# State-space mixer followed by a top-3 mixture of experts, sixteen batches

A Trainium2 kernel in raw Bass, and a series of changes to it. Each change is traced through the code, then its result is given.

The kernel runs a gated state-space mixer and then a mixture of 12 experts on each of 16 batches of 512 tokens. `mixer_alone` prepares most of the weights and the first mixer, `body` interleaves the mixer of one batch with the experts of the batch before it, and `mixture_alone` finishes the last experts. Each of the five queues `PE`, `DVE`, `AC`, `PO` and `SP` gets its own stream, and only semaphores order one stream against another. Most weights arrive by DMA in staging buffers that borrow space from working buffers, and are then split into a rounded `hi` part and a remainder `lo`, so that `mm3` can multiply in three passes. The expert weights form 24 tiles; the last eight are staged through five late slots, of which slot 0 is `Gh[0]`.

## The inputs

The reference program's inputs, by name, type and shape:

~~~text
L0_attn_x: float32 [16, 512, 128]
L0_attn_Wz: float32 [128, 256]
L0_attn_Win: float32 [128, 648]
L0_attn_Wzg: float32 [256, 512]
L0_attn_Wout: float32 [512, 128]
L0_attn_dt_bias: float32 [8]
L0_attn_A_log: float32 [8]
L0_attn_D_param: float32 [8]
L0_ffn_P_w: float32 [64, 128]
L0_ffn_U1: float32 [12, 64]
L0_ffn_U2: float32 [12, 64]
L0_ffn_U3: float32 [12, 64]
L0_ffn_W1: float32 [12, 512, 128]
L0_ffn_W2: float32 [12, 128, 512]
L0_ffn_b2: float32 [12, 128]
~~~

## The kernel

This version passes the check below. Parts that the changes do not touch are left out, as marked.

~~~python
from contextlib import ExitStack
import numpy as np
import concourse.bass as bass
from concourse import mybir
F32 = mybir.dt.float32
F32R = mybir.dt.float32r
I32 = mybir.dt.int32
U32 = mybir.dt.uint32
ALU = mybir.AluOpType
ACT = mybir.ActivationFunctionType
AX = mybir.AxisListType
P = 128
D = 128
NB, T = 16, 512
NC = T // P
H, HD, NS = 8, 64, 64
NQ = H // 2
DI = H * HD
DZ = 2 * D
NK = DZ // P
E, TOPK = 12, 3
HID = 512
NH = HID // P
NG = E * D // T
EG = E // NG
NR = 3
WCOLS = 32
B2ROW = E * NC
LN_EPS = 1e-5
LOG_EXP = "natural_log_exp_and_others"
MIX_USES = (
# ... lines 32 to 39 left out
MIX_USE = {u[0]: n for n, u in enumerate(MIX_USES)}
NX = 2
class Batch:
# ... lines 43 to 46 left out
    def index(self):
        if self.reg is None:
            return self.off
        return self.reg + self.off if self.off else self.reg
class Product:
    def __init__(self, sem, name, n, step=1):
        self.sem, self.name, self.n, self.step = sem, name, n, step
        self.done = 0
def layer_program(nc, x, Wz, Win, Wzg, Wout, dt_bias, A_log, D_param, P_w, U1T, U2T, U3T, W1T, W2T, b2, out):
    ctx = ExitStack()
    with ctx:
        def sb(name, shape, dt=F32):
            return ctx.enter_context(nc.sbuf_tensor(name, shape, dt))
# ... lines 60 to 62 left out
        wz_hi, wz_lo = sb("wz_hi", [P, DZ], F32R), sb("wz_lo", [P, DZ], F32R)
        wx_hi, wx_lo = sb("wx_hi", [P, DI], F32R), sb("wx_lo", [P, DI], F32R)
        wzg_hi, wzg_lo = sb("wzg_hi", [P, NK, DI], F32R), sb("wzg_lo", [P, NK, DI], F32R)
        wbdt = sb("wbdt", [P, NS + H])
        wout = sb("wout", [P, NQ, D])
        router = sb("router", [P, NR * E])
        b2_sb = sb("b2_sb", [P, NC, D])
# ... lines 70 to 77 left out
        BT, CT = sb("BT", [P, T]), sb("CT", [P, T])
        B_tok = sb("B_tok", [P, NC, NS])
        Xd = sb("Xd", [P, NC, DI])
        Gm = sb("Gm", [P, NC, P])
        Gh = [sb(f"Gh{n}", [P, NC, P]) for n in range(2)]
        Wt = sb("Wt", [P, 2, 2 * T])
        S, St = sb("S", [P, NC - 1, NQ * HD]), sb("St", [P, NQ * HD])
        pw, ut = S[0:P_w.shape[0], 0, 0:D], S[0:P_w.shape[0], 0, D:2 * D]
        ctd = sb("ctd", [P, 2, T - P])
        dA_t, cum_t = sb("dA_t", [P, P]), sb("cum_t", [P, P])
        seg_b = [sb(f"seg_b{n}", [P, T]) for n in range(2)]
        zg = sb("zg", [P, NQ, T])
        dt_s = sb("dt_s", [P, 6, NC * H])
        delta, a_rows = sb("delta", [P, NC, H]), sb("a_rows", [P, H, NC])
        a = a_rows[:, :, :].rearrange("p h c -> p c h")
        a_hi, a_lo = sb("a_hi", [P, NC, H], F32R), sb("a_lo", [P, NC, H], F32R)
        ends = sb("ends", [P, (NC - 1) * H])
        total = sb("total", [P, NC * NQ])
        silu = Wt[:, 0, :].rearrange("p (k t) -> p k t", k=NK)
        strict = zg[:, 0, 0:P]
        Xde = Wt[:, :, :].rearrange("p a b -> p (a b)")[:, 0:(NC - 1) * DI].rearrange("p (c n) -> p c n", c=NC - 1)
        rows = sb("rows", [P, P])
        row_b = [sb(f"row_b{n}", [P, T]) for n in range(2)]
        dw_dram = nc.dram_tensor("dw_rows", (E, T), F32, kind="Internal").ap()
        dA_dram = nc.dram_tensor("dA_rows", (H, T), F32, kind="Internal").ap()
        cum_dram = nc.dram_tensor("cum_rows", (H, T), F32, kind="Internal").ap()
# ... lines 104 to 118 left out
        xb = [ctx.enter_context(nc.psum_tensor(f"mix_bank{n}", [P, T], F32)) for n in range(NX)]
        hb = [ctx.enter_context(nc.psum_tensor(f"exp_bank{n}", [P, T], F32)) for n in range(NH)]
        rb = ctx.enter_context(nc.psum_tensor("turn_bank", [P, T], F32))
        unit = ctx.enter_context(nc.psum_tensor("unit_bank", [P, T], F32))
        prods = {}
        def product(name, n, step=1):
            prods[name] = Product(ctx.enter_context(nc.semaphore(name)), name, n, step)
        for name, n in dict(
            ps_xT=1, xT=1, xT_lo=1, ps_dtB=1, dt_raw=1, dt_v=15, dt_s=2, dt_q=1, a_split=1, ps_BC=1, BC=1,
            ps_z=NK, tanh=NK, silu=NK, silu_hi=NK, silu_lo=NK, ps_X=NC, Xd=NC, ps_zg=NQ, zg=NQ,
            ps_dA=1, dA=1, ecum=1, ps_G=1, Gm=1, ps_ends=1, ends=1, end_dt=1, Xde=NC - 1,
            ps_st=2, state=NC - 1, st_tmp=NC - 2, ctd=NQ, scan=H, G_dt=H, G_skip=H, W=H,
            ps_yq=NQ, gated=NQ, ps_out=1, v=1,
            ln1_v=7, ln1_s=2, x1=1, ps_x1T=1, x1T=1, ps_lg=1, lg=1, rt_v=8, rt_s=1, dw=1, ps_dwT=1, dwT=1,
            xw=E, xw_hi=E, xw_lo=E, ps_h=E - 1, ps_h_full=NH, gelu=NH,
# ... lines 134 to 141 left out
        for n in range(2):
            product(f"row_in{n}", E // 2, 16)
            product(f"seg_in{n}", H // 2, 16)
            product(f"ctd_in{n}", NQ, 16)
        sems = {n: ctx.enter_context(nc.semaphore("set_" + n)) for n in
                ("win", "wz", "wzg", "wbdt", "small", "decay_par", "ring0", "ring1", "ring2", "ring3",
                 "late0", "late1", "late2", "late3", "late4", "b2_in", "x_first", "w_hi", "w_lo0", "w_lo1",
                 "ident", "masks", "cast", "chain", "alog", "neg_a", "ps_r", "router", "pad", "zero")}
        waited = {}
        def wait(eng, name, b, k=None):
            p = prods[name]
            v = b.off * p.n * p.step + (p.n if k is None else k) * p.step
            seen = waited.setdefault(id(eng), {})
            if (b.reg is None and v <= 0) or seen.get(name, -10**9) >= v:
                return
            seen[name] = v
            eng.wait_ge(p.sem, v if b.reg is None else b.reg * (p.n * p.step) + v)
            if eng is SP:
                alone(SP)
# ... lines 161 to 170 left out
        def mm3(ps, pairs, start=True, stop=True, before=lambda j: None):
            last = None
            n = len(pairs)
            for j, (s_hi, s_lo, m_hi, m_lo) in enumerate(pairs):
                before(j)
                nc.tensor.matmul(ps, s_hi, m_hi, start=start and j == 0, stop=False)
                nc.tensor.matmul(ps, s_hi, m_lo, start=False, stop=False)
                last = nc.tensor.matmul(ps, s_lo, m_hi, start=False, stop=stop and j == n - 1)
            return last
        def mix_bank(b, use):
            n = MIX_USE[use]
            if n >= NX:
                before, owner = n - NX, b
            else:
                before, owner = max(m for m in range(len(MIX_USES)) if m % NX == n), b.prev()
            name, reader, k = MIX_USES[before]
            if name == "dwT":
                owner = owner.prev()
                if owner.reg is None and owner.off == 0:
                    name, reader, k = MIX_USES[MIX_USE["lg"] - NX]
            wait(nc.tensor, reader, owner, k)
            return xb[n % NX]
        def first(b):
            return b.reg is None and b.off == 0
        def bank_of(use):
            return xb[MIX_USE[use] % NX]
        tok = lambda c: slice(c * P, (c + 1) * P)
        PE, DVE, AC, PO, SP = nc.tensor, nc.vector, nc.scalar, nc.gpsimd, nc.sync
        NCAST = 7
        mix_stage = Xd[:, :, :].rearrange("p c n -> p (c n)")
        st_win, st_wz = mix_stage[:, 0:648], mix_stage[:, 648:904]
        st_wzg = Wt[:, 1, :].rearrange("p (k n) -> p k n", k=NK)
        def round_rest(n, src, hi, lo, scale=None):
            if scale is None:
                DVE.tensor_copy(hi, src).then_inc(sems["chain"], 1)
            DVE.wait_ge(sems["chain"], n)
            if scale is None:
                DVE.tensor_tensor(lo, src, hi.bitcast(F32), ALU.subtract).then_inc(sems["cast"], 1)
            else:
                DVE.scalar_tensor_tensor(lo, src, scale, hi.bitcast(F32), ALU.mult, ALU.subtract).then_inc(sems["cast"], 1)
        def setup(eng):
            if eng is SP:
                SP.dma_start(x_in[:, :, :], x[0].rearrange("(c p) d -> p c d", p=P)).then_inc(prods["x_in"].sem, 16)
                SP.dma_start(st_win, Win[:, :]).then_inc(sems["win"], 16)
                SP.dma_start(st_wz, Wz[:, :]).then_inc(sems["wz"], 16)
                SP.dma_start(bias_b[:, :], dt_bias.partition_broadcast(P)).then_inc(sems["decay_par"], 16)
                SP.dma_start(neg_a[:, :], A_log.partition_broadcast(P)).then_inc(sems["decay_par"], 16)
                SP.dma_start(d_b[:, :], D_param.partition_broadcast(P)).then_inc(sems["decay_par"], 16)
                SP.dma_start(st_wzg, Wzg.rearrange("(k p) n -> p k n", p=P)).then_inc(sems["wzg"], 16)
                SP.wait_ge(sems["pad"], 6)
                SP.dma_start(dA_dram.rearrange("h (c t) -> (h c) t", t=P), cum_t[0:H * NC, :]).then_inc(sems["zero"], 16)
                SP.dma_start(pw, P_w[:, :]).then_inc(sems["small"], 16)
                for r, u in enumerate((U1T, U2T, U3T)):
                    SP.dma_start(ut[:, r * E:(r + 1) * E], u[:, :]).then_inc(sems["small"], 16)
                load_w(SP, range(RING))
                SP.dma_start(wout[:, :, :], Wout.rearrange("(q p) n -> p q n", p=P)).then_inc(sems["small"], 16)
            if eng is PO:
# ... lines 228 to 237 left out
                for m in (upper[:, :], strict):
                    PO.memset(m, 1.0).then_inc(sems["masks"], 1)
                PO.memset(dwpad[:, :, :], 0.0).then_inc(sems["masks"], 1)
                PO.iota(iota_i[:, :], pattern=[[1, E]], base=0, channel_multiplier=0).then_inc(sems["masks"], 1)
                PO.wait_ge(sems["masks"], 4)
                PO.affine_select(out=upper[:, :], in_=upper[:, :], compare_op=ALU.is_ge, fill=0.0, base=0,
                                 pattern=[[1, P]], channel_multiplier=-1).then_inc(sems["masks"], 1)
                PO.affine_select(out=strict, in_=strict, compare_op=ALU.is_gt, fill=0.0, base=0,
                                 pattern=[[-1, P]], channel_multiplier=1).then_inc(sems["masks"], 1)
            if eng is DVE:
                DVE.wait_ge(sems["win"], 16)
                DVE.wait_ge(sems["pad"], 1)
                round_rest(1, st_win[:, 0:2 * NS], wbc_hi[:, :], wbc_lo[:, :])
                DVE.tensor_copy(wbdt[:, 0:NS], st_win[:, 0:NS]).then_inc(sems["wbdt"], 1)
                DVE.tensor_copy(wbdt[:, NS:NS + H], st_win[:, 2 * NS:2 * NS + H]).then_inc(sems["wbdt"], 1)
            if eng is PE:
                PE.wait_ge(sems["ident"], 2)
            if eng is AC:
                AC.preload_act_table_set(LOG_EXP)
                AC.wait_ge(sems["pad"], 6)
        def setup_z(eng):
            if eng is DVE:
                DVE.wait_ge(sems["wz"], 16)
                round_rest(2, st_wz, wz_hi[:, :], wz_lo[:, :])
                round_rest(3, st_win[:, 2 * NS + H:], wx_hi[:, :], wx_lo[:, :])
            if eng is PE:
                PE.wait_ge(sems["cast"], 1)
                PE.wait_ge(sems["wbdt"], 2)
        def setup_zg(eng):
            if eng is AC:
                AC.wait_ge(sems["wzg"], 16)
                AC.activation(wzg_hi[:, :, :], st_wzg, ACT.Copy, scale=0.5).then_inc(sems["chain"], 1)
            if eng is DVE:
                DVE.wait_ge(sems["masks"], 6)
                DVE.wait_ge(sems["ident"], 2)
                DVE.tensor_copy(strict_r[:, :], strict).then_inc(sems["cast"], 1)
                DVE.tensor_copy(iota_e[:, :], iota_i[:, :]).then_inc(sems["cast"], 1)
                DVE.tensor_copy(unit[:, :], ident4[:, :]).then_inc(sems["cast"], 1)
                round_rest(4, st_wzg, wzg_hi[:, :, :], wzg_lo[:, :, :], 0.5)
                DVE.wait_ge(sems["cast"], NCAST)
                DVE.wait_ge(sems["decay_par"], 48)
        NW, RING, LATE = 2 * E, 4, 4
        N1, NV = 16, 8
        late_slot = (0, 1, 2, 3, 0, 1, 4, 0)
        late_stage = [Gh[0][:, :, :].rearrange("p c t -> p (c t)"),
# ... lines 283 to 290 left out
        def w_stage(k):
            if k < N1:
                return fbuf[:, k % RING, :], sems[f"ring{k % RING}"], 16 * (k // RING + 1)
            slot = late_slot[k - N1]
            return late_stage[slot], sems[f"late{slot}"], 16 * late_slot[:k - N1 + 1].count(slot)
        def w_before(k):
            if k < N1:
                return k - RING
            same = [j for j in range(N1, k) if late_slot[j - N1] == late_slot[k - N1]]
            return same[-1] if same else -1
        def on_dve(k):
            return k < NV and k % 2 == 1
        def rests(k):
            return (k + 1) // 2 if on_dve(k) else (k // 2 + 1 if k < NV else k - NV // 2 + 1)
        def load_w(eng, ks):
            for k in ks:
                at, landed, n = w_stage(k)
                if eng is SP:
                    old = w_before(k)
                    if old >= 0:
                        SP.wait_ge(sems["w_hi"], old + 1)
                        SP.wait_ge(sems["w_lo1" if on_dve(old) else "w_lo0"], rests(old))
                        SP.wait_ge(landed, n - 16)
                    SP.dma_start(at, w_tile(k)[0]).then_inc(landed, 16)
        def split_w(eng, ks):
            for k in ks:
                _, hi, lo = w_tile(k)
                at, landed, n = w_stage(k)
                if eng is AC:
                    AC.wait_ge(landed, n)
                    AC.copy(hi, at).then_inc(sems["w_hi"], 1)
                if eng is (DVE if on_dve(k) else PO):
                    eng.wait_ge(sems["w_hi"], k + 1)
                    eng.tensor_tensor(lo, at, hi.bitcast(F32), ALU.subtract).then_inc(sems["w_lo1" if on_dve(k) else "w_lo0"], 1)
                if k + RING < N1:
                    load_w(eng, [k + RING])
        def load_b2(eng):
            if eng is SP:
# ... lines 329 to 334 left out
        def late_over(eng):
            if eng is SP:
                SP.wait_ge(sems["w_lo0"], rests(N1 + LATE - 1))
        def first_weights_ready(eng):
            if eng in (PE, DVE, AC):
                eng.wait_ge(sems["w_lo0"], rests(N1 - 1))
                eng.wait_ge(sems["w_lo1"], rests(NV - 1))
                eng.wait_ge(sems["w_hi"], N1)
        def second_weights_ready(eng):
            if eng is PE:
                PE.wait_ge(sems["b2_in"], 16 * NC)
            if eng in (PE, AC, DVE):
                eng.wait_ge(sems["w_lo0"], rests(NW - 1))
        def neg_a_ready(eng):
            if eng is AC:
# ... lines 350 to 364 left out
        def mix_x(eng, b, early=False):
            if eng is PE:
                if early:
                    PE.wait_ge(sems["x_first"], 16)
                else:
                    wait(PE, "x_in", b)
                xs = acc if early else x_in
                ps = mix_bank(b, "xT")
                for c in range(NC):
# ... lines 374 to 384 left out
        def mix_dt(eng, b):
# ... lines 386 to 394 left out
            if eng is AC:
# ... lines 396 to 399 left out
                sig("dt_raw", AC.copy(delta[:, :, :], ps[:, :, NS:NS + H]))
        def mix_step(eng, b):
            e, u, den, one, m, q = (dt_s[:, n, :] for n in range(6))
            flat = delta[:, :, :].rearrange("p c h -> p (c h)")
            if eng is AC:
                AC.preload_act_table_set(LOG_EXP)
                wait(AC, "dt_v", b, 4)
                sig("dt_s", AC.activation(e, e, ACT.Exp))
                wait(AC, "dt_v", b, 5)
                sig("dt_s", AC.activation(m, u, ACT.Ln))
            if eng is DVE:
                wait(DVE, "dt_v", b, 8)
                sig("dt_q", DVE.reciprocal(q, den))
            if eng is PO:
                n = [0]
                def step(ins):
                    link(PO, "dt_v", b, ins, n)
                    alone(PO)
                wait(PO, "dt_raw", b)
                step(PO.tensor_tensor(delta[:, :, :], delta[:, :, :], bias_b[:, :].unsqueeze(1).to_broadcast([P, NC, H]),
                                      ALU.add))
                step(PO.tensor_scalar(e, flat, 0.0, None, ALU.min))
                step(PO.tensor_scalar(flat, flat, 0.0, None, ALU.max))
                step(PO.tensor_tensor(e, e, flat, ALU.subtract))
                wait(PO, "dt_s", b, 1)
                alone(PO)
                step(PO.tensor_scalar(u, e, 1.0, None, ALU.add))
                step(PO.tensor_scalar(den, u, -1.0, None, ALU.add))
                step(PO.tensor_scalar(one, den, 0.0, None, ALU.is_equal))
                step(PO.tensor_tensor(den, den, one, ALU.add))
                wait(PO, "dt_q", b)
                step(PO.tensor_tensor(q, q, e, ALU.mult))
                wait(PO, "dt_s", b, 2)
                step(PO.tensor_tensor(q, q, m, ALU.mult))
                step(PO.tensor_tensor(one, one, e, ALU.mult))
                step(PO.tensor_tensor(q, q, one, ALU.add))
                step(PO.tensor_tensor(flat, flat, q, ALU.add))
                wait(PO, "ps_ends", b.prev())
                wait(PO, "ps_dA", b.prev())
                step(PO.tensor_tensor(a, delta[:, :, :], neg_a[:, :].unsqueeze(1).to_broadcast([P, NC, H]), ALU.mult))
                step(PO.tensor_copy(a_hi[:, :, :], a))
                sig("a_split", PO.tensor_tensor(a_lo[:, :, :], a, a_hi[:, :, :].bitcast(F32), ALU.subtract))
# ... lines 442 to 458 left out
        def x_rows(b):
            return x[b.index()].rearrange("(c p) d -> p c d", p=P) if b.reg is None else \
                x[bass.ds(b.index(), 1), :, :].rearrange("o (c p) d -> p (o c) d", p=P)
        def out_rows(b):
            return out[b.index()].rearrange("(c p) d -> p c d", p=P) if b.reg is None else \
                out[bass.ds(b.index(), 1), :, :].rearrange("o (c p) d -> p (o c) d", p=P)
        def mix_z(eng, b):
            for k in range(NK):
                if eng is PE:
                    wait(PE, "xT_lo", b)
                    ps = mix_bank(b, f"z{k}")
                    w = slice(k * P, (k + 1) * P)
                    sig("ps_z", mm3(ps[:, :], [(wz_hi[:, w], wz_lo[:, w], xT_hi[:, :], xT_lo[:, :])]))
                if eng is AC:
                    wait(AC, "ps_z", b, k + 1)
                    wait(AC, "ps_yq", b.prev())
                    sig("tanh", AC.activation(silu[:, k, :], bank_of(f"z{k}")[:, :], ACT.Tanh, scale=0.5))
                if eng is DVE:
                    wait(DVE, "tanh", b, k + 1)
                    sig("silu", DVE.scalar_tensor_tensor(silu[:, k, :], silu[:, k, :], 1.0, bank_of(f"z{k}")[:, :],
                                                         ALU.add, ALU.mult))
        def mix_silu_split(eng, b):
            for k in range(NK):
                if eng is AC:
                    wait(AC, "silu", b, k + 1)
                    wait(AC, "ps_y", b.prev().prev())
                    sig("silu_hi", AC.copy(sp_hi[:, k, :], silu[:, k, :]))
                if eng is PO:
                    wait(PO, "silu_hi", b, k + 1)
                    sig("silu_lo", PO.tensor_tensor(sp_lo[:, k, :], silu[:, k, :], sp_hi[:, k, :].bitcast(F32),
                                                    ALU.subtract))
        def mix_X(eng, b, cs):
            for c in cs:
                if eng is PE:
                    ps = mix_bank(b, f"X{c}")
                    sig("ps_X", mm3(ps[:, :], [(xT_hi[:, tok(c)], xT_lo[:, tok(c)], wx_hi[:, :], wx_lo[:, :])]))
                if eng is DVE:
                    wait(DVE, "ps_X", b, c + 1)
                    wait(DVE, "ps_yq", b.prev())
                    sig("Xd", DVE.tensor_copy(Xd[:, c, :], bank_of(f"X{c}")[:, :]))
# ... lines 499 to 540 left out
        def start_row(b, q):
            wait(SP, "ps_yq", b if q >= 2 else b.prev(), q - 1 if q >= 2 else None)
            for j in range(2):
                sig(f"ctd_in{q % 2}", SP.dma_start(ctd[j * NS:(j + 1) * NS, q % 2, :],
                                                   cum_dram[2 * q + j, P:T].partition_broadcast(NS)))
        def mix_scores(eng, b):
            if eng is PE:
                wait(PE, "BC", b)
                ps = mix_bank(b, "G")
                for c in range(NC):
                    last = PE.matmul(ps[:, tok(c)], BT[:, tok(c)], CT[:, tok(c)], start=True, stop=True)
                sig("ps_G", last)
            if eng is AC:
                wait(AC, "ps_G", b)
                wait(AC, "G_dt", b.prev())
                sig("Gm", AC.copy(Gm[:, :, :].rearrange("p c t -> p (c t)"), bank_of("G")[:, :]))
# ... lines 557 to 587 left out
        def mix_states(eng, b):
            N = NQ * HD
            place = (("st01", 0, 1), ("st01", N, 1), ("st2", 0, 2))
            if eng is PE:
                for c, (use, at, _) in enumerate(place):
                    if c != 1:
                        wait(PE, "Xde", b, 2 if c == 0 else 3)
                        ps = mix_bank(b, use)
                    xv = Xde[:, c, :].rearrange("p (q j n) -> p j q n", j=2, n=HD)
                    for j in range(2):
                        last = PE.matmul(ps[j * NS:(j + 1) * NS, at:at + N].rearrange("p (q n) -> p q n", n=HD),
                                         B_tok[:, c, :], xv[:, j], start=True, stop=True)
                    if c > 0:
                        sig("ps_st", last)
            if eng is DVE:
                for c, (use, at, k) in enumerate(place):
                    ps = bank_of(use)[:, at:at + N]
                    wait(DVE, "ps_st", b, k)
                    wait(DVE, "ps_yq", b.prev())
                    if c == 0:
                        sig("state", DVE.tensor_copy(S[:, 0, :], ps))
                    else:
                        wait(DVE, "state", b, c)
                        sig("st_tmp", DVE.tensor_tensor(
                            St[:, :].rearrange("p (q n) -> p q n", n=HD), S[:, c - 1, :].rearrange("p (q n) -> p q n", n=HD),
                            total[:, c * NQ:(c + 1) * NQ].unsqueeze(2).to_broadcast([P, NQ, HD]), ALU.mult))
                        wait(DVE, "st_tmp", b, c)
                        sig("state", DVE.tensor_tensor(S[:, c, :], St[:, :], ps, ALU.add))
        def mix_score_step(eng, b, h):
            G = Gh[h % 2]
            if eng is AC:
                wait(AC, "Gm", b)
                if h >= 2:
                    wait(AC, "W", b, h - 1)
                else:
                    wait(AC, "W", b.prev())
                for c in range(NC):
                    last = AC.activation(G[:, c, :], Gm[:, c, :], ACT.Copy, scale=delta[:, c, h:h + 1])
                sig("G_dt", last)
        def mix_score_skip(eng, b, h):
            G = Gh[h % 2]
            if eng is DVE:
                wait(DVE, "G_dt", b, h + 1)
                flat = G[:, :, :].rearrange("p c t -> p (c t)")
                sig("G_skip", DVE.scalar_tensor_tensor(flat, unit[:, :], d_b[:, h:h + 1], flat, ALU.mult, ALU.add))
        def mix_decay(eng, b, h):
            q, j = divmod(h, 2)
            W = Wt[:, q % 2, j * T:(j + 1) * T]
            if eng is DVE:
                wait(DVE, f"seg_in{h % 2}", b, h // 2 + 1)
                wait(DVE, "ps_st", b)
                if q >= 2:
                    wait(DVE, "ps_yq", b, q - 1)
                sig("scan", DVE.tensor_tensor_scan(W, seg_b[h % 2][:, :], unit[:, :], 0.0, ALU.mult, ALU.add))
            if eng is SP and h + 2 < H:
                wait(SP, "scan", b, h + 1)
                seg_row(b, h + 2)
            if eng is PO:
                wait(PO, "scan", b, h + 1)
                wait(PO, "G_skip", b, h + 1)
                sig("W", PO.tensor_tensor(W, W, Gh[h % 2][:, :, :].rearrange("p c t -> p (c t)"), ALU.mult))
        def mix_from_start(eng, b, q):
            if eng is DVE:
                wait(DVE, f"ctd_in{q % 2}", b, 2 * (q // 2 + 1))
                wait(DVE, "BC", b)
                sig("ctd", DVE.tensor_tensor(ctd[:, q % 2, :], ctd[:, q % 2, :], CT[:, P:T], ALU.mult))
        def mix_y(eng, b, q):
            if eng is PE:
                ps = mix_bank(b, f"y{q}")
                wait(PE, "W", b, 2 * q + 2)
                for c in range(NC):
                    for j in range(2):
                        h = 2 * q + j
                        at = j * T + c * P
                        PE.matmul(ps[j * HD:(j + 1) * HD, tok(c)], Xd[:, c, h * HD:(h + 1) * HD],
                                  Wt[:, q % 2, at:at + P], start=(c == 0), stop=False)
                wait(PE, "state", b)
                wait(PE, "ctd", b, q + 1)
                alone(PE)
                for c in range(1, NC):
                    for j in range(2):
                        n = slice(j * NS, (j + 1) * NS)
                        last = PE.matmul(ps[j * HD:(j + 1) * HD, tok(c)], S[n, c - 1, q * HD:(q + 1) * HD],
                                         ctd[n, q % 2, (c - 1) * P:c * P],
                                         start=False, stop=c == NC - 1)
                sig("ps_yq", last)
            if eng is SP and q + 2 < NQ:
                start_row(b, q + 2)
            if eng is DVE:
                wait(DVE, "ps_yq", b, q + 1)
                wait(DVE, "zg", b, q + 1)
                sig("gated", DVE.tensor_tensor(zg[:, q, :], bank_of(f"y{q}")[:, :], zg[:, q, :], ALU.mult))
# ... lines 680 to 763 left out
        def route_weights(eng, b):
            NGR = NC * NR
# ... lines 766 to 801 left out
        def route_rows(eng, b):
            if eng is PE:
                wait(PE, "lg", b)
                wait(PE, "dwr", b)
                alone(PE)
                ps = hb[1] if first(b) else mix_bank(Batch(b.reg, b.off + 1), "dwT")
                alone(PE)
                sig("ps_dwT", PE.transpose(ps[:, 0:P], dwpad[:, :, :].rearrange("p e c -> p (e c)"), ident[:, :]))
            if eng is AC:
                wait(AC, "ps_dwT", b)
                wait(AC, "ps_b2", b.prev())
                wait(AC, "dw_out", b.prev())
                sig("dwT", AC.copy(rows[:, :], (hb[1] if first(b) else bank_of("dwT"))[:, 0:P]))
            if eng is SP:
                wait(SP, "dwT", b)
# ... lines 817 to 821 left out
        def expert_weight(b, e):
            sig(f"row_in{e % 2}", SP.dma_start(row_b[e % 2][:, :], dw_dram[e].partition_broadcast(P)))
        def expert_prep(eng, b, e):
            expert_row(eng, b, e)
            expert_split(eng, b, e)
        def expert_row(eng, b, e):
            if eng is DVE:
# ... lines 829 to 833 left out
                sig("xw", DVE.tensor_tensor(wide[e % 2], rb[:, :], row_b[e % 2][:, :], ALU.mult))
            if eng is SP and e + 2 < E:
                wait(SP, "xw", b, e + 1)
                expert_weight(b, e + 2)
        def expert_split(eng, b, e):
            at = (e + 2) % NH
            if eng is AC:
                wait(AC, "xw", b, e + 1)
                wait(AC, "ps_y", b.prev())
                if e >= 4:
                    wait(AC, "ps_h", b, e - 3)
                elif e >= 2 and (b.reg is not None or b.off < NB - 1):
                    wait(AC, "ps_zg", Batch(b.reg, b.off + 1))
                sig("xw_hi", AC.copy(sp_hi[:, at, :], wide[e % 2]))
            if eng is PO:
                wait(PO, "xw_hi", b, e + 1)
                sig("xw_lo", PO.tensor_tensor(sp_lo[:, at, :], wide[e % 2], sp_hi[:, at, :].bitcast(F32), ALU.subtract))
        def expert_in(eng, b, e):
            if eng is PE:
                at = (e + 2) % NH
                if e == 0:
                    wait(PE, "comb", b.prev())
                wait(PE, "xw_lo", b, e + 1)
                for hc in range(NH):
                    w = slice(hc * P, (hc + 1) * P)
                    last = mm3(hb[hc][:, :], [(w1_hi[:, e, w], w1_lo[:, e, w], sp_hi[:, at, :], sp_lo[:, at, :])],
                               start=(e == 0), stop=(e == E - 1))
                    if e == E - 1:
                        sig("ps_h_full", last)
                if e < E - 1:
                    sig("ps_h", last)
        def expert_gelu(eng, b):
            for k in range(NH):
                g = wide[k % 2]
                if eng is AC:
                    wait(AC, "ps_h_full", b, k + 1)
                    if k >= 2:
                        wait(AC, "gelu_hi", b, k - 1)
                        wait(AC, ("gelu_lo", "gelu_lo_v")[k % 2], b, k // 2)
                    else:
                        wait(AC, "xw_hi", b)
                        wait(AC, "xw_lo", b)
                    sig("gelu", AC.activation(g, hb[k][:, :], ACT.Gelu))
                lo = (sp_lo[:, k, :], g, sp_hi[:, k, :].bitcast(F32), ALU.subtract)
                if eng is DVE:
# ... lines 879 to 881 left out
                    if k % 2:
                        wait(DVE, "gelu_hi", b, k + 1)
                        sig("gelu_lo_v", DVE.tensor_tensor(*lo))
                if eng is PO and k % 2 == 0:
                    wait(PO, "gelu_hi", b, k + 1)
                    sig("gelu_lo", PO.tensor_tensor(*lo))
# ... lines 888 to 898 left out
        def expert_out(eng, b, c, gs=range(NG)):
            per = E + 1
            for g in gs:
                m = c * NG + g
                if eng is PE:
                    if m < NH:
                        wait(PE, "gelu", b, m + 1)
                    else:
                        before = m - NH
                        wait(PE, "comb", b, before // NG * per + (before % NG + 1) * EG)
# ... lines 909 to 914 left out
                if eng is DVE:
                    wait(DVE, "ps_y", b, m + 1)
                    for s in range(EG):
# ... lines 918 to 922 left out
                        if e == 1:
                            sig("comb", DVE.tensor_scalar(dst, ps, w, None, ALU.mult))
                        else:
                            sig("comb", DVE.scalar_tensor_tensor(dst, ps, w, dst, ALU.mult, ALU.add))
            if eng is DVE and NG - 1 in gs:
                wait(DVE, "comb", b, (c + 1) * per - 1)
                sig("comb", DVE.tensor_tensor(acc[:, c, :], acc[:, c, :], acc_odd[:, :], ALU.add))
# ... lines 930 to 941 left out
        def experts(eng, b, es, ahead):
            for e in es:
                while ahead[0] <= min(e + 2, E - 1):
                    expert_prep(eng, b, ahead[0])
                    ahead[0] += 1
                expert_in(eng, b, e)
        def body(eng, b, front_next, norm_before=True):
            p, nxt = b.prev(), Batch(b.reg, b.off + 1)
            ahead = [4]
            if norm_before:
                expert_split(eng, p, 0)
                mix_scores(eng, b)
                mix_silu_split(eng, b)
                mix_rates(eng, b)
                mix_ends(eng, b)
            elif eng is PE:
                wait(PE, "lg", p)
                wait(PE, "dwT", p)
            if norm_before:
                expert_prep(eng, p, 1)
            expert_in(eng, p, 0)
            if norm_before:
                mix_X(eng, b, [2])
                expert_norm_stats(eng, p.prev())
                mix_zg(eng, b)
                mix_X(eng, b, [3])
                norm_root(eng, p.prev(), "ln2")
            expert_prep(eng, p, 2)
            expert_in(eng, p, 1)
            expert_prep(eng, p, 3)
            if norm_before:
                mix_states(eng, b)
            else:
                split_w(eng, range(N1 + LATE, NW - 1))
                load_w(eng, [NW - 1])
                split_w(eng, [NW - 1])
                if eng is AC:
                    AC.wait_ge(sems["w_lo0"], rests(NW - 1))
            mix_score_step(eng, b, 0)
            experts(eng, p, [2], ahead)
            mix_score_skip(eng, b, 0)
            mix_decay(eng, b, 0)
            mix_score_step(eng, b, 1)
            e = 3
            for q in range(NQ):
                mix_from_start(eng, b, q)
                experts(eng, p, [e], ahead)
                mix_score_skip(eng, b, 2 * q + 1)
                mix_decay(eng, b, 2 * q + 1)
                if q < NQ - 1:
                    mix_score_step(eng, b, 2 * q + 2)
                if q > 0:
                    mix_y(eng, b, q - 1)
                experts(eng, p, [e + 1], ahead)
                if q == NQ - 1 and norm_before:
                    expert_norm(eng, p.prev())
                e += 2
                if q < NQ - 1:
                    mix_score_skip(eng, b, 2 * q + 2)
                    mix_decay(eng, b, 2 * q + 2)
                    mix_score_step(eng, b, 2 * q + 3)
            experts(eng, p, range(e, E), ahead)
            mix_y(eng, b, NQ - 1)
            expert_gelu(eng, p)
            if not norm_before:
                second_weights_ready(eng)
            expert_b2(eng, p)
# ... lines 1009 to 1018 left out
            if front_next:
                mix_x(eng, nxt)
            expert_out(eng, p, 2, range(1, NG))
            route_rows(eng, b)
            if front_next:
                mix_bc(eng, nxt)
                mix_dt(eng, nxt)
            expert_out(eng, p, 3, range(0, 1))
            if front_next:
                mix_z(eng, nxt)
                mix_step(eng, nxt)
            expert_out(eng, p, 3, range(1, NG - 1))
            expert_row(eng, b, 0)
            if front_next:
                mix_X(eng, nxt, [0, 1])
            expert_out(eng, p, 3, range(NG - 1, NG))
        def mixer_alone(eng, b):
            mix_x(eng, b)
            setup_z(eng)
            neg_a_ready(eng)
            mix_bc(eng, b)
            mix_dt(eng, b)
            if eng is PE:
                PE.wait_ge(sems["cast"], 3)
            mix_z(eng, b)
            if eng is not DVE:
                setup_zg(eng)
                mix_step(eng, b)
            mix_silu_split(eng, b)
            mix_X(eng, b, range(2))
            if eng is DVE:
                setup_zg(eng)
                mix_step(eng, b)
            mix_scores(eng, b)
            split_w(eng, range(0, 2))
            if eng is PE:
                PE.wait_ge(sems["masks"], 6)
                PE.wait_ge(sems["cast"], NCAST)
            if eng in (SP, DVE):
                eng.wait_ge(sems["zero"], 16)
            mix_rates(eng, b)
            mix_ends(eng, b)
            mix_X(eng, b, [2])
            split_w(eng, range(2, 4))
            mix_zg(eng, b)
            mix_X(eng, b, [3])
            router_product(eng)
            mix_score_step(eng, b, 0)
            mix_score_step(eng, b, 1)
            mix_score_skip(eng, b, 0)
            mix_score_skip(eng, b, 1)
            mix_states(eng, b)
            mix_decay(eng, b, 0)
            split_w(eng, range(4, 8))
            nxt = Batch(None, 1)
            k = 8
            for q in range(NQ):
                mix_from_start(eng, b, q)
                if q > 0:
                    mix_score_skip(eng, b, 2 * q + 1)
                mix_decay(eng, b, 2 * q + 1)
                if q > 0:
                    mix_y(eng, b, q - 1)
                if q < NQ - 1:
                    mix_score_step(eng, b, 2 * q + 2)
                split_w(eng, [k])
                if q < NQ - 1:
                    mix_score_skip(eng, b, 2 * q + 2)
                    mix_decay(eng, b, 2 * q + 2)
                    mix_score_step(eng, b, 2 * q + 3)
                    split_w(eng, [k + 1])
                k += 2
            mix_y(eng, b, NQ - 1)
            split_w(eng, [k - 1])
            if eng is SP:
                SP.dma_start(acc[:, :, :], x_rows(nxt)).then_inc(sems["x_first"], 16)
            late_free(eng)
            load_w(eng, range(N1, N1 + LATE))
            load_b2(eng)
            mix_out(eng, b)
            if eng is PE:
                PE.wait_ge(sems["router"], 1)
            first_weights_ready(eng)
            if eng is not DVE:
                mix_x(eng, nxt, True)
            route_stats(eng, b)
            if eng is DVE:
                mix_x(eng, nxt, True)
            mix_bc(eng, nxt)
            mix_dt(eng, nxt)
            if eng is not DVE:
                mix_step(eng, nxt)
            route_scale(eng, b)
            if eng is DVE:
                mix_step(eng, nxt)
            mix_load_next(eng, b)
            route_transpose(eng, b)
            route_logits(eng, b)
            split_w(eng, range(N1, N1 + LATE))
            if eng is SP:
                wait(SP, "ps_xT", nxt)
            load_w(eng, range(N1 + LATE, NW - 1))
            if eng is not DVE:
                mix_z(eng, nxt)
            route_weights(eng, b)
            route_rows(eng, b)
            if eng is DVE:
                mix_z(eng, nxt)
            mix_silu_split(eng, nxt)
            mix_X(eng, nxt, [0, 1])
            mix_scores(eng, nxt)
            late_over(eng)
            mix_rates(eng, nxt)
            mix_ends(eng, nxt)
            mix_X(eng, nxt, [2])
            expert_row(eng, b, 0)
            expert_split(eng, b, 0)
            mix_zg(eng, nxt)
            mix_X(eng, nxt, [3])
            expert_prep(eng, b, 1)
            mix_states(eng, nxt)
        def mixture_alone(eng, b):
            ahead = [4]
            expert_split(eng, b, 0)
            expert_prep(eng, b, 1)
            expert_in(eng, b, 0)
            expert_prep(eng, b, 2)
            expert_in(eng, b, 1)
            expert_prep(eng, b, 3)
            experts(eng, b, [2, 3], ahead)
            expert_norm_stats(eng, b.prev())
            if eng is AC:
                AC.preload_act_table_set(LOG_EXP)
            norm_root(eng, b.prev(), "ln2")
            experts(eng, b, [4, 5], ahead)
            expert_norm(eng, b.prev())
            experts(eng, b, range(6, E), ahead)
            expert_gelu(eng, b)
            expert_b2(eng, b)
            for c in range(NC):
                expert_out(eng, b, c)
            expert_norm_stats(eng, b)
            if eng is AC:
                AC.preload_act_table_set(LOG_EXP)
            norm_root(eng, b, "ln2")
            expert_norm(eng, b)
        def program(eng):
            waited[id(eng)] = {}
            setup(eng)
            mixer_alone(eng, Batch(None, 0))
            body(eng, Batch(None, 1), True, norm_before=False)
            waited[id(eng)] = {}
            with eng.Fori(2, NB - 1) as i:
# ... lines 1172 to 1194 left out
        for p in prods.values():
            written = 3 if p.name != "x_in" else 2
            assert p.done % p.n == 0 and p.done // p.n >= written, (p.name, p.done, p.n)
def kernel(L0_attn_x, L0_attn_Wz, L0_attn_Win, L0_attn_Wzg, L0_attn_Wout, L0_attn_dt_bias, L0_attn_A_log,
           L0_attn_D_param, L0_ffn_P_w, L0_ffn_U1, L0_ffn_U2, L0_ffn_U3, L0_ffn_W1, L0_ffn_W2, L0_ffn_b2):
# ... lines 1200 to 1212 left out
    aps = [nc.dram_tensor("in_" + k, v.shape, mybir.dt.from_np(v.dtype), kind="ExternalInput").ap() for k, v in arrays.items()]
    res = nc.dram_tensor("result", (NB, T, D), F32, kind="ExternalOutput").ap()
# ... lines 1215 to 1218 left out
~~~

## The check

Each version is built for the chip and then run in the instruction-level simulator with its race detector on. The run must end, and the outputs must be finite and agree with the reference within bounds. A version can fail by a data race (a PSUM bank conflict among them), a semaphore race, a deadlock, NaN or inf, wrong values, a read of memory that it has not written, or a refusal by the build. The simulator fills memory that was never written with NaN and refuses most reads of bytes that still belong to an earlier tile.

## Change 1, to the kernel above

~~~diff
--- before.py
+++ after.py
@@ -199,7 +199,7 @@
         NCAST = 7
         mix_stage = Xd[:, :, :].rearrange("p c n -> p (c n)")
         st_win, st_wz = mix_stage[:, 0:648], mix_stage[:, 648:904]
-        st_wzg = Wt[:, 1, :].rearrange("p (k n) -> p k n", k=NK)
+        st_wzg = mix_stage[:, 904:904 + NK * DI].rearrange("p (k n) -> p k n", k=NK)
         def round_rest(n, src, hi, lo, scale=None):
             if scale is None:
                 DVE.tensor_copy(hi, src).then_inc(sems["chain"], 1)
@@ -253,7 +253,6 @@
             if eng is PE:
                 PE.wait_ge(sems["ident"], 2)
             if eng is AC:
-                AC.preload_act_table_set(LOG_EXP)
                 AC.wait_ge(sems["pad"], 6)
         def setup_z(eng):
             if eng is DVE:
@@ -957,8 +956,9 @@
             elif eng is PE:
                 wait(PE, "lg", p)
                 wait(PE, "dwT", p)
-            if norm_before:
-                expert_prep(eng, p, 1)
+            if not norm_before and eng is AC:
+                AC.wait_ge(sems["w_lo0"], rests(NW - 1))
+            expert_prep(eng, p, 1)
             expert_in(eng, p, 0)
             if norm_before:
                 mix_X(eng, b, [2])
@@ -1041,14 +1041,10 @@
             if eng is PE:
                 PE.wait_ge(sems["cast"], 3)
             mix_z(eng, b)
-            if eng is not DVE:
-                setup_zg(eng)
-                mix_step(eng, b)
+            setup_zg(eng)
+            mix_step(eng, b)
             mix_silu_split(eng, b)
             mix_X(eng, b, range(2))
-            if eng is DVE:
-                setup_zg(eng)
-                mix_step(eng, b)
             mix_scores(eng, b)
             split_w(eng, range(0, 2))
             if eng is PE:
@@ -1065,31 +1061,26 @@
             router_product(eng)
             mix_score_step(eng, b, 0)
             mix_score_step(eng, b, 1)
+            mix_states(eng, b)
             mix_score_skip(eng, b, 0)
-            mix_score_skip(eng, b, 1)
-            mix_states(eng, b)
             mix_decay(eng, b, 0)
             split_w(eng, range(4, 8))
             nxt = Batch(None, 1)
             k = 8
             for q in range(NQ):
                 mix_from_start(eng, b, q)
-                if q > 0:
-                    mix_score_skip(eng, b, 2 * q + 1)
+                mix_score_skip(eng, b, 2 * q + 1)
                 mix_decay(eng, b, 2 * q + 1)
-                if q > 0:
-                    mix_y(eng, b, q - 1)
                 if q < NQ - 1:
                     mix_score_step(eng, b, 2 * q + 2)
-                split_w(eng, [k])
-                if q < NQ - 1:
+                    split_w(eng, range(k, k + 2))
+                    k += 2
                     mix_score_skip(eng, b, 2 * q + 2)
                     mix_decay(eng, b, 2 * q + 2)
                     mix_score_step(eng, b, 2 * q + 3)
-                    split_w(eng, [k + 1])
-                k += 2
-            mix_y(eng, b, NQ - 1)
-            split_w(eng, [k - 1])
+                else:
+                    split_w(eng, range(k, N1))
+                mix_y(eng, b, q)
             if eng is SP:
                 SP.dma_start(acc[:, :, :], x_rows(nxt)).then_inc(sems["x_first"], 16)
             late_free(eng)
@@ -1106,11 +1097,7 @@
                 mix_x(eng, nxt, True)
             mix_bc(eng, nxt)
             mix_dt(eng, nxt)
-            if eng is not DVE:
-                mix_step(eng, nxt)
             route_scale(eng, b)
-            if eng is DVE:
-                mix_step(eng, nxt)
             mix_load_next(eng, b)
             route_transpose(eng, b)
             route_logits(eng, b)
@@ -1124,6 +1111,7 @@
             route_rows(eng, b)
             if eng is DVE:
                 mix_z(eng, nxt)
+            mix_step(eng, nxt)
             mix_silu_split(eng, nxt)
             mix_X(eng, nxt, [0, 1])
             mix_scores(eng, nxt)
@@ -1135,8 +1123,10 @@
             expert_split(eng, b, 0)
             mix_zg(eng, nxt)
             mix_X(eng, nxt, [3])
-            expert_prep(eng, b, 1)
+            split_w(eng, range(N1 + LATE, NW - 1))
             mix_states(eng, nxt)
+            load_w(eng, [NW - 1])
+            split_w(eng, [NW - 1])
         def mixture_alone(eng, b):
             ahead = [4]
             expert_split(eng, b, 0)
~~~

The change stages `st_wzg` in `Xd`, drops a table preload, reorders `mixer_alone`, adds late weight splits at its end, and moves `expert_prep(eng, p, 1)` into `body`. Two things are to be checked: whether each late tile is loaded and split once, while its staging buffer is free, across `mixer_alone` and `body`, and whether `st_wzg` is fully read before `mix_X` overwrites it.

`mixer_alone` now ends with `split_w(eng, range(N1 + LATE, NW - 1))`, `load_w(eng, [NW - 1])` and `split_w(eng, [NW - 1])`, and the `else` branch of `body` still holds the same three calls. Weight tiles 20 to 23 are split twice and 23 is loaded twice. The first pass already brings `w_lo0` to `rests(23)` = 20.

After the second pass `AC` again waits for `w_lo0` at 20, which is met. The waits inside `mix_score_step(eng, b, 0)` are on `Gm` and on `W` of batch 0. None covers the second copy of tile 23 out of slot 0, which is `Gh[0]`, so the write of `Gh[0]` races with that read. `PO`'s second subtraction from `Gh[0]` is equally uncovered and sits on another engine, so a chip can be harmed too. The repeated split of tile 20 also takes tile 23's bytes from `Gh[0]`; that shows only when outputs are compared, after the race.

`setup_zg` now precedes `mix_X` on every engine, and `DVE` waits there for `chain` at 4 and `cast` at 7, so `st_wzg` is read in time.

Verdict: it fails with a data race.

Result: the version failed with a data race.

~~~text
RaceCondition: Single-core race (core 0)
WRITE(Gh0) without proper synchronization with prior op READ(Gh0) which is Activation instruction #116, but this WRITE is only synchronized with Activation instructions through #110.
Prior Instruction I-4729 : ACT TensorCopy wait:S[set_late0]>=48 out=[dt.float32r@w2_hi_set+5632:[[6144, 128], [1, 512]]] in=[dt.float32@Gh0_set:[[512, 128], [1, 512]]]  update:S[set_w_hi]++1
Current Instruction I-4733 : ACT Activation wait:S[W]>=8 out=[dt.float32@Gh0_set:[[512, 128], [1, 128]]] in=[dt.float32@Gm_set:[[512, 128], [1, 128]], 0, dt.float32@delta_set:[[32, 128], [1, 1]], 0] func=ActivationFunctionType.Copy 
~~~

## Change 2, to the kernel above

~~~diff
--- before.py
+++ after.py
@@ -199,7 +199,7 @@
         NCAST = 7
         mix_stage = Xd[:, :, :].rearrange("p c n -> p (c n)")
         st_win, st_wz = mix_stage[:, 0:648], mix_stage[:, 648:904]
-        st_wzg = Wt[:, 1, :].rearrange("p (k n) -> p k n", k=NK)
+        st_wzg = mix_stage[:, 904:904 + NK * DI].rearrange("p (k n) -> p k n", k=NK)
         def round_rest(n, src, hi, lo, scale=None):
             if scale is None:
                 DVE.tensor_copy(hi, src).then_inc(sems["chain"], 1)
@@ -253,7 +253,6 @@
             if eng is PE:
                 PE.wait_ge(sems["ident"], 2)
             if eng is AC:
-                AC.preload_act_table_set(LOG_EXP)
                 AC.wait_ge(sems["pad"], 6)
         def setup_z(eng):
             if eng is DVE:
@@ -957,8 +956,9 @@
             elif eng is PE:
                 wait(PE, "lg", p)
                 wait(PE, "dwT", p)
-            if norm_before:
-                expert_prep(eng, p, 1)
+            if not norm_before and eng is AC:
+                AC.wait_ge(sems["w_lo0"], rests(NW - 1))
+            expert_prep(eng, p, 1)
             expert_in(eng, p, 0)
             if norm_before:
                 mix_X(eng, b, [2])
@@ -971,12 +971,6 @@
             expert_prep(eng, p, 3)
             if norm_before:
                 mix_states(eng, b)
-            else:
-                split_w(eng, range(N1 + LATE, NW - 1))
-                load_w(eng, [NW - 1])
-                split_w(eng, [NW - 1])
-                if eng is AC:
-                    AC.wait_ge(sems["w_lo0"], rests(NW - 1))
             mix_score_step(eng, b, 0)
             experts(eng, p, [2], ahead)
             mix_score_skip(eng, b, 0)
@@ -1041,14 +1035,10 @@
             if eng is PE:
                 PE.wait_ge(sems["cast"], 3)
             mix_z(eng, b)
-            if eng is not DVE:
-                setup_zg(eng)
-                mix_step(eng, b)
+            setup_zg(eng)
+            mix_step(eng, b)
             mix_silu_split(eng, b)
             mix_X(eng, b, range(2))
-            if eng is DVE:
-                setup_zg(eng)
-                mix_step(eng, b)
             mix_scores(eng, b)
             split_w(eng, range(0, 2))
             if eng is PE:
@@ -1065,31 +1055,26 @@
             router_product(eng)
             mix_score_step(eng, b, 0)
             mix_score_step(eng, b, 1)
+            mix_states(eng, b)
             mix_score_skip(eng, b, 0)
-            mix_score_skip(eng, b, 1)
-            mix_states(eng, b)
             mix_decay(eng, b, 0)
             split_w(eng, range(4, 8))
             nxt = Batch(None, 1)
             k = 8
             for q in range(NQ):
                 mix_from_start(eng, b, q)
-                if q > 0:
-                    mix_score_skip(eng, b, 2 * q + 1)
+                mix_score_skip(eng, b, 2 * q + 1)
                 mix_decay(eng, b, 2 * q + 1)
-                if q > 0:
-                    mix_y(eng, b, q - 1)
                 if q < NQ - 1:
                     mix_score_step(eng, b, 2 * q + 2)
-                split_w(eng, [k])
-                if q < NQ - 1:
+                    split_w(eng, range(k, k + 2))
+                    k += 2
                     mix_score_skip(eng, b, 2 * q + 2)
                     mix_decay(eng, b, 2 * q + 2)
                     mix_score_step(eng, b, 2 * q + 3)
-                    split_w(eng, [k + 1])
-                k += 2
-            mix_y(eng, b, NQ - 1)
-            split_w(eng, [k - 1])
+                else:
+                    split_w(eng, range(k, N1))
+                mix_y(eng, b, q)
             if eng is SP:
                 SP.dma_start(acc[:, :, :], x_rows(nxt)).then_inc(sems["x_first"], 16)
             late_free(eng)
@@ -1106,11 +1091,7 @@
                 mix_x(eng, nxt, True)
             mix_bc(eng, nxt)
             mix_dt(eng, nxt)
-            if eng is not DVE:
-                mix_step(eng, nxt)
             route_scale(eng, b)
-            if eng is DVE:
-                mix_step(eng, nxt)
             mix_load_next(eng, b)
             route_transpose(eng, b)
             route_logits(eng, b)
@@ -1124,6 +1105,7 @@
             route_rows(eng, b)
             if eng is DVE:
                 mix_z(eng, nxt)
+            mix_step(eng, nxt)
             mix_silu_split(eng, nxt)
             mix_X(eng, nxt, [0, 1])
             mix_scores(eng, nxt)
@@ -1135,8 +1117,10 @@
             expert_split(eng, b, 0)
             mix_zg(eng, nxt)
             mix_X(eng, nxt, [3])
-            expert_prep(eng, b, 1)
+            split_w(eng, range(N1 + LATE, NW - 1))
             mix_states(eng, nxt)
+            load_w(eng, [NW - 1])
+            split_w(eng, [NW - 1])
         def mixture_alone(eng, b):
             ahead = [4]
             expert_split(eng, b, 0)
~~~

The change stages `st_wzg` in `Xd`, drops a table preload, reorders `mixer_alone`, and moves the last weight splits from `body` into `mixer_alone` and `expert_prep(eng, p, 1)` the other way. Two things are to be checked: whether `setup_zg` finishes reading `st_wzg` before `mix_X` overwrites it, and whether the last tile's split finishes reading `Gh[0]` before `mix_score_step` writes it.

`st_wzg` is columns 904 to 1927 of `Xd`, which chunks 1 to 3 of `mix_X` overwrite. `setup_zg(eng)` now stands ahead of `mix_X(eng, b, range(2))` on every engine. `AC`'s copy of `st_wzg` is the fourth count of `chain`, and `DVE`'s subtraction in `round_rest(4, ...)` waits for 4. Of the seven counts of `cast`, three come from the first three `round_rest` calls, three from `strict_r`, `iota_e` and `unit`, and one from that subtraction. `DVE.wait_ge(sems["cast"], NCAST)` waits for all seven, so both reads end before `DVE` writes chunk 1.

`split_w` takes weight tiles 0 to 23 once each, all in `mixer_alone`. `PO` raises `w_lo0` for four even tiles below 8 and for the sixteen from 8 on, 20 in all. For tile 23 it first waits for `w_hi` at 24, `AC`'s own copy. In `body`, `AC.wait_ge(sems["w_lo0"], rests(NW - 1))` waits for 20 before `mix_score_step`, so both reads of `Gh[0]` are over. Tile 23's load needs `w_hi` 21 and `w_lo0` 17, which the earlier split of tile 20 supplies, so the wait is met.

Verdict: it passes the check.

Result: the version passed the check.

## Change 3, on top of change 2

~~~diff
--- before.py
+++ after.py
@@ -305,8 +305,8 @@
             for k in ks:
                 at, landed, n = w_stage(k)
                 if eng is SP:
-                    old = w_before(k)
-                    if old >= 0:
+                    old = k - RING if k < N1 else k - LATE
+                    if old >= (0 if k < N1 else N1):
                         SP.wait_ge(sems["w_hi"], old + 1)
                         SP.wait_ge(sems["w_lo1" if on_dve(old) else "w_lo0"], rests(old))
                         SP.wait_ge(landed, n - 16)
~~~

The change makes `load_w` wait on tile `k - LATE` for late tiles, where it waited on the tile that `w_before` names from `late_slot`. Two things are to be checked: whether the waits for tile 22 on `w_hi` and `w_lo0` can always be met, and whether tile 23's DMA starts only after both split reads of the tile that last held its staging buffer.

`LATE` is 4, so weight tiles 20 and 21 still wait on 16 and 17. For tile 22 the new `old` is 18: `w_hi` at 19, `w_lo0` at `rests(18)` = 15, and its own `late4` at 0. `AC` and `PO` supply these counts in `split_w(eng, range(N1, N1 + LATE))`, whose DMAs stand earlier in `SP`'s stream. These waits can be met.

For tile 23, `late_slot[7]` is 0, so it lands in `Gh[0]`, last held by tile 20. `w_before` names 20, which asks for `w_hi` at 21 and `w_lo0` at 17. The new `old` is 19, which asks for 20 and 16, counts complete without tile 20's split. The remaining wait, `late0` at 32, says only that tile 20's bytes have landed. `AC` copies tile 20 after `expert_split` and `mix_zg`, so `SP` can start tile 23's DMA first.

That DMA takes `late0` to 48, while `AC` waits only for 32 before reading tile 20 from `Gh[0]`. The read is unordered against the DMA's write, a data race, and tile 20's `hi` can receive tile 23's bytes.

Verdict: it fails with a data race.

Result: the version failed with a data race.

~~~text
RaceCondition: Single-core race (core 0)
READ(Gh0) without proper synchronization with prior op WRITE(Gh0) that updates set_late0 to 48, but this READ only waited on set_late0 >= 32. The prior op is SDMA packets on HWDGE queue of SP (qSPDynamicHW) engines 0,1,2,3,4,5,6,7,8,9,10,11,12,13,14,15 (#72 on engine 0).
Prior Instruction I-223 :  SP DMACopy wait:S[set_late0]>=32 out=[dt.float32@Gh0_set:[[512, 128], [1, 512]]] in=[dt.float32@in_W2T_set+590848:[[1536, 128], [1, 512]]] queue=qSPDynamicHW mode=Copy oob_is_err=True cce_op=AluOpType.bypass single_packet=False ant_dge_precooked=True  update:S[set_late0]+=16
Current Instruction I-4707 : ACT TensorCopy wait:S[set_late0]>=32 out=[dt.float32r@w2_hi_set+4096:[[6144, 128], [1, 512]]] in=[dt.float32@Gh0_set:[[512, 128], [1, 512]]]  update:S[set_w_hi]++1
~~~

## Change 4, on top of change 2

~~~diff
--- before.py
+++ after.py
@@ -956,8 +956,6 @@
             elif eng is PE:
                 wait(PE, "lg", p)
                 wait(PE, "dwT", p)
-            if not norm_before and eng is AC:
-                AC.wait_ge(sems["w_lo0"], rests(NW - 1))
             expert_prep(eng, p, 1)
             expert_in(eng, p, 0)
             if norm_before:
~~~

The change removes the wait of `AC` on `w_lo0` that stood in `body` before `expert_prep(eng, p, 1)` when `norm_before` is false. Two things are to be checked: whether the remaining waits order `PO`'s read of the last tile from `Gh[0]` before `AC` writes `Gh[0]` in `mix_score_step`, and whether every other late staging buffer is fully read before its next writer.

`PO` subtracts weight tile 23 from `Gh[0]` at the end of `mixer_alone`, after `w_hi` at 24, which is `AC`'s copy of it. Later in `PO`'s stream comes `xw_lo` of expert 1, which reads `wide[1]`. The Trainium skill's page "TensorE: Matmul & The Clock Gate" calls GPSIMD strict FIFO per Q7 core, so a finished `xw_lo` of expert 1 implies a finished subtraction. `DVE` rewrites `wide[1]` for expert 3. The version it starts from is race-free, so that write is ordered after `PO`'s read; the removed wait looked only at earlier `PO` work and cannot supply that order. `expert_split` for expert 3 makes `AC` wait for `xw` at 4, that very write, before `mix_score_step` writes `Gh[0]`.

Tile 20's reads still precede tile 23's DMA through `w_hi` 21 and `w_lo0` 17, and `late_over` still waits for tiles 16 to 19. `PO` subtracts tiles 21 and 22 before tile 23, so the same chain covers them. Until that chain closes, `expert_split` on `AC` writes only `sp_hi` and raises only `xw_hi`, which in the printed lines holds only `PO` and, later, `AC` itself. `second_weights_ready` later holds `PE`, `AC` and `DVE` for `w_lo0` at 20.

Verdict: it passes the check.

Result: the version passed the check.

## Change 5, to the kernel above

~~~diff
--- before.py
+++ after.py
@@ -253,7 +253,6 @@
             if eng is PE:
                 PE.wait_ge(sems["ident"], 2)
             if eng is AC:
-                AC.preload_act_table_set(LOG_EXP)
                 AC.wait_ge(sems["pad"], 6)
         def setup_z(eng):
             if eng is DVE:
~~~

The change removes the call `AC.preload_act_table_set(LOG_EXP)` from the `AC` branch of `setup` and keeps the wait on `pad` after it. Two things are to be checked: whether every activation that `AC` issues before the preload in `mix_step` runs with a table set that holds its function, and whether no semaphore count or ordering that another engine relies on comes from the removed call.

In `mixer_alone`, the activations printed for `AC` ahead of `mix_step` are the two `ACT.Tanh` of `mix_z` and the `ACT.Copy` of `setup_zg`. `mix_step` has its own `AC.preload_act_table_set(LOG_EXP)` before `ACT.Exp` and `ACT.Ln`. The Trainium skill's page "ScalarE: Activation LUTs" states that a function missing from the active set gives a wrong result without a fault, and that a compiler pass normally prevents this by putting a load before every activation that needs one. It lists copy among the functions in every set. An early preload therefore decides when a load of about 2.7 µs is paid, and each function still finds its table.

The removed call takes only `LOG_EXP`. It names no tensor and carries no `.then_inc`, so it neither fills a buffer nor raises a count. `AC.wait_ge(sems["pad"], 6)` stays and keeps `AC` behind the same six increments. `chain` still receives its fourth count from `setup_zg`, and `dt_s` still receives two per batch from `Exp` and `Ln`. No wait on any engine loses a producer, so order and values are unchanged.

Verdict: it passes the check.

Result: the version passed the check.
